# A change to a kernel

A Trainium2 kernel in Tile for eight cores. Each change is traced through the code before it is run; then its result is given, and at the end why.

## The inputs

From the reference program:

~~~python
kernel_name = 'mk_xattn_seq_d1_seqx_r4_edb9d5'
~~~

The reference program's inputs, by name, type and shape, before any split over the cores:

~~~text
x: bfloat16 [8, 256, 256]
ctx_1024: bfloat16 [8, 256, 256]
mask_BxSxS2_fk0: bfloat16 [8, 256, 256]
L0_xattn_Wq: bfloat16 [256, 256]
L0_xattn_bq: bfloat16 [256]
L0_xattn_Wk: bfloat16 [256, 256]
L0_xattn_bk: bfloat16 [256]
L0_xattn_Wv: bfloat16 [256, 256]
L0_xattn_bv: bfloat16 [256]
L0_xattn_Wo: bfloat16 [256, 256]
L0_xattn_bo: bfloat16 [256]
L0_xattn_Wg: bfloat16 [256, 256]
L0_xattn_bg: bfloat16 [256]
L0_xattn_W1: bfloat16 [1024, 256]
L0_xattn_b1: bfloat16 [1024]
L0_xattn_W2: bfloat16 [256, 1024]
L0_xattn_b2: bfloat16 [256]
L0_xattn_g1: bfloat16 [256]
L0_xattn_be1: bfloat16 [256]
L0_xattn_g2: bfloat16 [256]
L0_xattn_be2: bfloat16 [256]
~~~

## The kernel

This version passes the check below.

~~~python
from contextlib import ExitStack
import concourse.bass as bass
import concourse.tile as tile
from concourse import mybir
from concourse.masks import make_identity
from concourse.libnrt import CoreAddress, get_dma_mask_from_physical
from concourse.replica_groups import logical_to_physical_core_id
F32 = mybir.dt.float32
BF = mybir.dt.bfloat16
ACT = mybir.ActivationFunctionType
ALU = mybir.AluOpType
ENG = mybir.EngineType
PFX = "L0_xattn_"
GROUPS = [list(range(8))]
LOW, MIN_RC, MAX_RC = 1.0e-34, 1.0e-34, 1.0e33
SHIFT = -74.0
def mask_to_rank0(rank):
    return get_dma_mask_from_physical(logical_to_physical_core_id(rank, 0), logical_to_physical_core_id(0, 0))
def input_shard_spec():
    b = (("core_a", "core_b", "hbm"), None, None)
    return {"x": b, "ctx_1024": b, "mask_BxSxS2_fk0": b}
def kernel(tc, ins, outs):
    nc = tc.nc
    out = outs[0]
    W = {k: ins[PFX + k] for k in ("Wq", "bq", "Wk", "bk", "Wv", "bv", "Wo", "bo", "Wg", "bg", "W1", "b1", "W2", "b2", "g1", "be1", "g2", "be2")}
    with ExitStack() as st:
        cp = st.enter_context(tc.sbuf_pool(name="const", bufs=1))
        wk = st.enter_context(tc.sbuf_pool(name="work", bufs=2))
        pp = st.enter_context(tc.sbuf_pool(name="pexp", bufs=4))
        ps = st.enter_context(tc.psum_pool(name="ps", bufs=1))
        res = cp.tile([128, 2, 256], BF, name="res")
        with tc.manual_schedule(engines={ENG.Pool, ENG.PE, ENG.Activation, ENG.DVE}):
            last, good, redo = compute(nc, tc, ins, W, cp, wk, pp, ps, res)
        tc.hold_ready_signals(GROUPS, behind=last.ins)
        res2 = cp.tile([128, 2, 256], BF, name="res2")
        ok = nc.values_load(good[0:1, 0:1], min_val=0, max_val=1)
        with tc.If(ok < 1):
            redo(res2)
        fine = nc.values_load(good[0:1, 0:1], engines=(ENG.Pool, ENG.SP), min_val=0, max_val=1)
        with tc.If(fine < 1):
            nc.sync.dma_start(out=res[:], in_=res2[:])
        every = [cp.tile([128, 8, 256], BF, name=f"every{s}") for s in range(2)]
        n_inc = sum(bin(mask_to_rank0(r)).count("1") for r in range(1, 8))
        with tc.collective(replica_groups=GROUPS, shared_outs=[e[:] for e in every], sems=2) as cc:
            for arm in tc.SwitchCoreId([ENG.Pool, ENG.SP], n=512):
                rank = arm.logical % 8
                if rank == 0:
                    cc.wait_entry_barrier(synchronizes=[e[:] for e in every])
                    nc.sync.dma_start(out=out[0].rearrange("(s p) d -> p s d", p=128), in_=res[:])
                    for s in range(2):
                        cc.wait_inc(cc.sems[s], n_inc, acquire=[every[s][:]])
                        nc.sync.dma_start(out=out[1:8, s * 128:(s + 1) * 128, :].rearrange("b p d -> p b d"), in_=every[s][:, 1:8, :])
                else:
                    base = arm.logical - rank
                    tp = logical_to_physical_core_id(base, arm.node_id_4)
                    tgt = CoreAddress.from_physical(tp)
                    for s in range(2):
                        cc.remote_dma(every[s][:, rank, :], res[:, s, :], remote_sem=cc.sems[s], pid=tgt.pnc, routing_id=tgt.rid,
                                      dma_engine_mask=get_dma_mask_from_physical(arm.pa.phys, tp))
def compute(nc, tc, ins, W, cp, wk, pp, ps, res):
    V, A, P, T = nc.vector, nc.scalar, nc.gpsimd, nc.tensor
    mm = T.matmul
    x_sb = cp.tile([128, 2, 256], BF, name="x_sb")
    nc.sync.dma_start(out=x_sb[:, 0, :], in_=ins["x"][0, :128, :])
    A.dma_start(out=x_sb[:, 1, :], in_=ins["x"][0, 128:, :])
    m_sb = cp.tile([128, 2, 256], BF, name="m_sb")
    nc.sync.dma_start(out=m_sb[:], in_=ins["mask_BxSxS2_fk0"][0].rearrange("(s p) t -> p s t", p=128))
    A.preload_act_table_set("natural_log_exp_and_others")
    WT = {}
    for n, src, kk, oo in (("Wq", W["Wq"][:, :], 2, 256), ("Wk", W["Wk"][:, :], 2, 256), ("Wv", W["Wv"][:, :], 2, 256), ("Wo", W["Wo"][:, :], 2, 256),
                           ("ctx", ins["ctx_1024"][0], 2, 256), ("Wg", W["Wg"][:, :], 2, 256), ("W1", W["W1"][:, :], 2, 1024)):
        WT[n] = cp.tile([128, kk, oo], BF, name=n + "T")
        nc.sync.dma_start_transpose(out=WT[n][:], in_=src)
    count = [0]
    def bank(i, shape, dt, name):
        count[0] += 1
        return ps.tile(shape, dt, name=f"{name}_{count[0]}", offset=int(2048 * i))
    z = cp.tile([128, 128], BF, name="z")
    V.memset(z[:], 0.0)
    def keep_busy(*widths, b=0):
        wps = bank(b, [128, 4, 128], F32, "wps")
        for w in widths:
            mm(wps[:, :w, :], lhsT=z[:], rhs=z[:, None, :].to_broadcast([128, w, 128]), start=True, stop=True)
    keep_busy(4, 4, 4, 4, 4, 4, 2)
    iot = cp.tile([128, 8], mybir.dt.int32, name="iot")
    P.iota(iot[:], pattern=[[-16, 8]], base=0, channel_multiplier=1)
    par = [cp.tile([6 + 6 * g, 128], BF, name=f"par{g}") for g in range(2)]
    bt = cp.tile([128, 1792], BF, name="bt")
    V.memset(bt[:], 0.0)
    BO = {"bv": 0, "bo": 256, "b2": 512, "b1": 768}
    rows = {"g1": (0, 0), "be1": (0, 2), "bq": (0, 4), "g2": (1, 0), "be2": (1, 2), "b1": (1, 4)}
    def load_par(n):
        g, r = rows[n]
        P.dma_start(out=par[g][r:r + W[n].shape[0] // 128, :], in_=W[n][:].rearrange("(k p) -> k p", p=128))
    def load_bias(n):
        P.dma_start(out=bt[0:1, BO[n]:BO[n] + W[n].shape[0]], in_=W[n][:].rearrange("(o d) -> o d", o=1))
    for n in ("g1", "be1", "bq"):
        load_par(n)
    ident = cp.tile([128, 128], BF, name="ident")
    make_identity(nc, ident[:])
    va = cp.tile([128, 2, 16, 17], BF, name="va")
    low = cp.tile([128, 8, 17], BF, name="low")
    def pool_loads(names):
        for n in names:
            if n == "bg":
                P.dma_start(out=bt[1:2, 256:512], in_=W["bg"][:].rearrange("(o d) -> o d", o=1))
            elif n in rows:
                load_par(n)
            else:
                load_bias(n)
    def pool_constants():
        P.memset(va[:, :, :, 16:17], 1.0)
        P.memset(low[:], 0.0)
        P.memset(low[0:1, :, 16:17], LOW)
    pool_loads(("bv",))
    pm = cp.tile([128, 8], F32, name="pm")
    ge = cp.tile([128, 8], F32, name="ge")
    V.tensor_scalar(ge[:], iot[:], 0, None, op0=ALU.is_ge)
    V.tensor_scalar(pm[:], iot[:], 15, None, op0=ALU.is_le)
    V.tensor_tensor(pm[:], pm[:], ge[:], op=ALU.mult)
    par2 = cp.tile([128, 2], F32, name="par2")
    V.tensor_reduce(par2[:], pm[:].rearrange("p (g e) -> p e g", e=2), axis=mybir.AxisListType.X, op=ALU.add)
    c_neg1e9 = cp.tile([128, 1], F32, name="c_neg1e9")
    V.memset(c_neg1e9[:], -1.0e9)
    c_eps = cp.tile([128, 1], F32, name="c_eps")
    V.memset(c_eps[:], 1e-5)
    ones = cp.tile([128, 128], BF, name="ones")
    V.memset(ones[:], 1.0)
    sel2 = cp.tile([128, 128], BF, name="sel2")
    def bias(ps, n):
        mm(ps, lhsT=sel2[:], rhs=bt[:, BO[n]:BO[n] + 256], start=True, stop=False)
    def biasT(ps, n, o, first):
        mm(ps, lhsT=bt[:, BO[n] + o:BO[n] + o + 128], rhs=sel2[:, :ps.shape[-1]], start=first, stop=False)
    mv = cp.tile([128, 2, 2], F32, name="mv1")
    st1 = cp.tile([128, 2, 6], F32, name="st1")
    rstd1 = cp.tile([128, 2, 1], F32, name="rstd1")
    def ln1_stats(s):
        V.bn_stats(st1[:, s, :], x_sb[:, s, :])
    def ln1_aggr(s):
        V.bn_aggr(mv[:, s, :], st1[:, s, :])
        A.activation(rstd1[:, s, :], mv[:, s, 1:2], ACT.Ln, bias=c_eps[:], scale=1.0)
    def ln1_exp(s):
        A.activation(rstd1[:, s, :], rstd1[:, s, :], ACT.Exp, scale=-0.5)
    mneg = cp.tile([128, 2, 256], BF, name="mneg")
    ln1_stats(0)
    V.tensor_scalar(sel2[:], iot[:, 0:1].to_broadcast([128, 128]), 1, None, op0=ALU.is_le)
    ln1_aggr(0)
    ln1_exp(0)
    ln1_stats(1)
    ln1_aggr(1)
    V.tensor_scalar(mneg[:], m_sb[:], -1.0, 4.0e9, op0=ALU.add, op1=ALU.mult)
    pool_loads(("bo", "bg", "g2", "be2", "b1"))
    for n in ("b1", "b2"):
        nc.sync.dma_start(out=bt[0:1, BO[n]:BO[n] + W[n].shape[0]], in_=W[n][:].rearrange("(o d) -> o d", o=1))
    WT["W2"] = cp.tile([128, 8, 256], BF, name="W2T")
    nc.sync.dma_start_transpose(out=WT["W2"][:], in_=W["W2"][:, :])
    pool_constants()
    wT = cp.tile([128, 2, 256], BF, name="wT")
    mT_ps = bank(4, [128, 2, 256], BF, "mT_ps")
    def turn_mask(q):
        for t in range(2):
            T.transpose(mT_ps[:, t, q * 128:(q + 1) * 128], m_sb[:, q, t * 128:(t + 1) * 128], ident[:])
    turn_mask(0)
    w0 = cp.tile([128, 2], BF, name="w0")
    A.activation(w0[:], mT_ps[:, :, 0], ACT.Exp, bias=c_neg1e9[:], scale=1.0e9)
    ln1_exp(1)
    prm = [cp.tile([128, 6 + 6 * g], F32, name=f"prm{g}") for g in range(2)]
    pps = [None, None]
    def tr_prm(g):
        n = par[g].shape[0]
        pps[g] = bank(5 - g, [128, n], BF, "pps")
        T.transpose(pps[g][:], par[g][:], ident[:n, :n])
    def make_prm(g):
        if g == 0:
            A.activation(prm[g][:], pps[g][:], ACT.Identity)
        else:
            V.tensor_copy(prm[g][:], pps[g][:])
    def col(n, i):
        g, r = rows[n]
        return prm[g][:, r + i:r + i + 1]
    keep_busy(2)
    tr_prm(0)
    xh = cp.tile([128, 2, 256], BF, name="xh")
    psT = [[bank(6 - 4 * s + k, [128, 128], BF, "psT") for k in range(2)] for s in range(2)]
    xnT = cp.tile([128, 2, 256], BF, name="xnT")
    kT = cp.tile([128, 2, 256], BF, name="kT")
    qm = cp.tile([128, 2, 2, 256], BF, name="qm")
    def ln1(s):
        V.tensor_scalar(xh[:, s, :], x_sb[:, s, :], mv[:, s, 0:1], rstd1[:, s, :], op0=ALU.subtract, op1=ALU.mult)
    def ln1_turn(s):
        for k in range(2):
            T.transpose(psT[s][k][:], xh[:, s, k * 128:(k + 1) * 128], ident[:])
    def ln1_evac(s):
        A.activation(xnT[:, 0, s * 128:(s + 1) * 128], psT[s][0][:], ACT.Identity, bias=col("be1", 0), scale=col("g1", 0))
        V.tensor_scalar(xnT[:, 1, s * 128:(s + 1) * 128], psT[s][1][:], col("g1", 1), col("be1", 1), op0=ALU.mult, op1=ALU.add)
    def proj(o, n, m, ss=slice(0, 256)):
        for k in range(2):
            mm(o, lhsT=WT[n][:, k, m * 128:(m + 1) * 128], rhs=xnT[:, k, ss], start=(k == 0), stop=(k == 1))
    def proj_k(o, m, ss=slice(0, 256), start=True, stop=False):
        for k in range(2):
            mm(o, lhsT=WT["Wk"][:, k, m * 128:(m + 1) * 128], rhs=xnT[:, k, ss], start=start and k == 0, stop=stop and k == 1)
    def mean_off(o, m, start=False, stop=True):
        for k in range(2):
            mm(o, lhsT=WT["Wk"][:, k, m * 128:(m + 1) * 128], rhs=xm[:, k:k + 1].to_broadcast([128, o.shape[-1]]),
               start=start and k == 0, stop=stop and k == 1)
    zs = bank(0, [128, 1], F32, "zs")
    xs = bank(1, [128, 2], F32, "xs")
    rz = cp.tile([128, 1], F32, name="rz")
    xg = cp.tile([128, 2], F32, name="xg")
    xm = cp.tile([128, 2], BF, name="xm")
    ln1(0)
    ln1_turn(0)
    V.tensor_scalar(w0[:], w0[:], 1.0e-6, None, op0=ALU.max)
    for t in range(2):
        mm(zs[:], lhsT=ones[:], rhs=w0[:, t:t + 1], start=(t == 0), stop=(t == 1))
    ln1(1)
    for k in range(2):
        for t in range(2):
            mm(xs[:, k:k + 1], lhsT=xh[:, t, k * 128:(k + 1) * 128], rhs=w0[:, t:t + 1], start=(t == 0), stop=(t == 1))
    ln1_turn(1)
    turn_mask(1)
    make_prm(0)
    V.reciprocal(rz[:], zs[:])
    ln1_evac(0)
    V.scalar_tensor_tensor(xg[:], xs[:], rz[:], prm[0][:, 0:2], op0=ALU.mult, op1=ALU.mult)
    ln1_evac(1)
    V.scalar_tensor_tensor(xm[:], xg[:], -1.0, prm[0][:, 2:4], op0=ALU.mult, op1=ALU.subtract)
    A.activation(wT[:, :, 0:128], mT_ps[:, :, 0:128], ACT.Exp, bias=c_neg1e9[:], scale=1.0e9)
    q00 = bank(0, [128, 128], F32, "q")
    q1 = bank(7, [128, 256], F32, "q")
    k0 = [bank((5, 1)[t], [128, 128], F32, "k") for t in range(2)]
    k1 = bank(6, [128, 256], F32, "k")
    proj(q00[:], "Wq", 0, slice(0, 128))
    def make_qm(m, q, s0, n):
        V.scalar_tensor_tensor(qm[:, m, :, s0:s0 + n], q[:, None, :].to_broadcast([128, 2, n]), col("bq", m),
                               par2[:, :, None].to_broadcast([128, 2, n]), op0=ALU.add, op1=ALU.mult)
    make_qm(0, q00, 0, 128)
    proj_k(k0[0][:], 0, slice(0, 128))
    proj_k(k0[1][:], 0, slice(128, 256))
    for t in range(2):
        mean_off(k0[t][:], 0)
    proj(q1[:], "Wq", 1)
    proj_k(k1[:], 1)
    vps = bank(7, [128, 2, 256], F32, "v_")
    def make_v(t):
        bias(vps[:, t, :], "bv")
        for k in range(2):
            mm(vps[:, t, :], lhsT=xnT[:, k, t * 128:(t + 1) * 128], rhs=WT["Wv"][:, k, :], start=False, stop=(k == 1))
    A.activation(kT[:, 0, 0:128], k0[0][:], ACT.Identity)
    V.tensor_copy(kT[:, 0, 128:256], k0[1][:])
    A.activation(wT[:, :, 128:256], mT_ps[:, :, 128:256], ACT.Exp, bias=c_neg1e9[:], scale=1.0e9)
    make_qm(1, q1, 0, 256)
    scs, pvs, pw = {}, {}, {}
    ON_PE = (1, 3, 7)
    SPLIT = {7: (5, 7)}
    PAIR = (2, 0, 2, 5, 0, 2, 0)
    def scores(*pieces):
        for c, i in pieces:
            scs.setdefault(c, [None, None])
            if c in SPLIT:
                scs[c][i] = bank(SPLIT[c][i], [128, 2, 2, 128], F32, "sc")[:]
            elif i == 0:
                sc = bank(PAIR[c], [128, 2, 2, 2, 128], F32, "sc")
                scs[c] = [sc[:, 0], sc[:, 1], sc]
        for t in range(2):
            for c, i in pieces:
                s, m, r = c // 4, c % 4 // 2, 64 * (c % 2) + 32 * i
                mm(scs[c][i][:, t], lhsT=kT[r:r + 32, m, t * 128:(t + 1) * 128], rhs=qm[r:r + 32, m, :, s * 128:(s + 1) * 128],
                   start=c not in ON_PE or t == 0, stop=c not in ON_PE)
    def mask_on_pe(c, halves=(0, 1)):
        s = c // 4
        for i in halves:
            for t in range(2):
                mm(scs[c][i][:, t], lhsT=mneg[:, s, t * 128:(t + 1) * 128], rhs=ident[:, None, :].to_broadcast([128, 2, 128]),
                   start=False, stop=(t == 1))
    def fill(s, n):
        for _ in range(n):
            mm(X[s]["pr"][:], lhsT=z[:], rhs=x_sb[:, s, :], start=False, stop=False)
    def expo(c):
        pw[c] = pp.tile([128, 2, 4, 128], BF, name="p")
        if c in SPLIT:
            for i in range(2):
                A.activation(pw[c][:, :, 2 * i:2 * i + 2], scs[c][i], ACT.Exp, bias=SHIFT, scale=0.25)
        else:
            A.activation(pw[c][:].rearrange("p t (i e) s -> p i t (e s)", i=2), scs[c][2][:].rearrange("p i t e s -> p i t (e s)"),
                         ACT.Exp, bias=SHIFT, scale=0.25)
    masked = {}
    def mul(c, ts=slice(0, 2), eng=V, js=slice(0, 4)):
        if c not in masked:
            masked[c] = pp.tile([128, 2, 4, 128], BF, name="pw")
        w, s = masked[c], c // 4
        return eng.tensor_tensor(w[:, ts, js], pw[c][:, ts, js], wT[:, ts, None, s * 128:(s + 1) * 128].to_broadcast(
            [128, ts.stop - ts.start, js.stop - js.start, 128]), op=ALU.mult)
    def pv0(s, half):
        t = bank(((7, 6), (2, 0))[s][half], [128, 8, 17], F32, "pv")
        mm(t[:], lhsT=sel2[:], rhs=low[:], start=True, stop=False)
        pvs[s, half] = t[:]
    def pvm(c, js=range(4), ts=(0, 1), end=True):
        s, c4 = c // 4, c % 4
        p = masked.get(c, pw[c])
        for j in js:
            for t in ts:
                h = 4 * c4 + j
                last = end and j == 3 and t == 1 and c4 % 2 == 1
                mm(pvs[s, h // 8][:, h % 8, :], lhsT=p[:, t, j, :], rhs=va[:, t, h, :], start=False, stop=last)
    X = [{}, {}]
    def pre(s, half):
        ss = slice(s * 128, (s + 1) * 128)
        if half == 0:
            X[s]["pr"] = bank(4 - s, [128, 256], F32, "pr")
            bias(X[s]["pr"][:], "bo")
            mm(X[s]["pr"][:], lhsT=ident[:], rhs=x_sb[:, s, :], start=False, stop=False)
        else:
            for k in range(2):
                mm(X[s]["pr"][:], lhsT=WT["ctx"][:, k, ss], rhs=WT["Wg"][:, k, :], start=False, stop=False)
    def norm(s, halves=(0, 1), between=lambda: None):
        if 0 in halves:
            X[s]["o"] = wk.tile([128, 16, 16], BF, name="o")
            X[s]["rc"] = wk.tile([128, 16, 1], F32, name="rc")
        o, rc = X[s]["o"], X[s]["rc"]
        pieces = [(slice(8 * i, 8 * i + 8), pvs[s, i]) for i in halves]
        for hs, pv in pieces:
            V.reciprocal(rc[:, hs], pv[:, :, 16:17])
            between()
            V.tensor_tensor(o[:, hs], pv[:, :, 0:16], rc[:, hs].to_broadcast([128, hs.stop - hs.start, 16]), op=ALU.mult)
    def oT(s, ks=(0, 1)):
        if 0 in ks:
            X[s]["oT_ps"] = [None, None]
            X[s]["oT"] = wk.tile([128, 2, 128], BF, name="oT")
            if s == 0:
                X[s]["oT_both"] = bank(6, [128, 2, 128], BF, "oT_ps")
        of = X[s]["o"][:].rearrange("p h d -> p (h d)")
        for k in ks:
            X[s]["oT_ps"][k] = X[s]["oT_both"][:, k, :] if s == 0 else bank((2, 0)[k], [128, 128], BF, "oT_ps")[:]
            T.transpose(X[s]["oT_ps"][k], of[:, k * 128:(k + 1) * 128], ident[:])
    def oT_evac(s, ks=(0, 1)):
        if s == 0:
            V.tensor_copy(X[s]["oT"][:], X[s]["oT_both"][:])
            return
        for k in ks:
            if k == 0:
                A.activation(X[s]["oT"][:, k], X[s]["oT_ps"][k], ACT.Identity)
            else:
                V.tensor_copy(X[s]["oT"][:, k], X[s]["oT_ps"][k])
    def wo(s, ks=(0, 1)):
        for k in ks:
            mm(X[s]["pr"][:], lhsT=X[s]["oT"][:, k, :], rhs=WT["Wo"][:, k, :], start=False, stop=(k == 1))
    def stats(s):
        st6 = X[s]["st6"] = wk.tile([128, 6], F32, name="st6")
        V.bn_stats(st6[:], X[s]["pr"][:])
    def aggr(s):
        X[s]["mv"] = wk.tile([128, 2], F32, name="mv2")
        V.bn_aggr(X[s]["mv"][:], X[s]["st6"][:])
    def rstd(s):
        r = X[s]["rstd"] = wk.tile([128, 1], F32, name="rstd")
        A.activation(r[:], X[s]["mv"][:, 1:2], ACT.Ln, bias=c_eps[:], scale=1.0)
        A.activation(r[:], r[:], ACT.Exp, scale=-0.5)
    def center(s):
        t = X[s]["t2c"] = wk.tile([128, 256], BF, name="t2c")
        if s == 0:
            nm = wk.tile([128, 1], F32, name="nm")
            P.tensor_scalar(nm[:], X[s]["mv"][:, 0:1], -1.0, None, op0=ALU.mult)
            A.activation(t[:], X[s]["pr"][:], ACT.Identity, bias=nm[:], scale=1.0)
        else:
            for k in range(2):
                kc = slice(k * 128, (k + 1) * 128)
                V.tensor_scalar(t[:, kc], X[s]["pr"][:, kc], X[s]["mv"][:, 0:1], None, op0=ALU.subtract)
    def diag(s):
        d = X[s]["dg"] = wk.tile([128, 128], BF, name="dg")
        V.tensor_scalar(d[:], ident[:], X[s]["rstd"][:], None, op0=ALU.mult)
    def lT(s):
        X[s]["lT_ps"] = [None, None]
        for k in range(2):
            X[s]["lT_ps"][k] = bank((7, 5)[k], [128, 128], F32, "lT")[:]
            mm(X[s]["lT_ps"][k], lhsT=X[s]["t2c"][:, k * 128:(k + 1) * 128], rhs=X[s]["dg"][:], start=True, stop=True)
    def lT_evac(s):
        l = X[s]["lT"] = [wk.tile([128, 128], BF, name=f"lTs{k}") for k in range(2)]
        A.activation(l[0][:], X[s]["lT_ps"][0], ACT.Identity, bias=col("be2", 0), scale=col("g2", 0))
        V.tensor_scalar(l[1][:], X[s]["lT_ps"][1], col("g2", 1), col("be2", 1), op0=ALU.mult, op1=ALU.add)
    PIECES = [(b, range(2 * i, 2 * i + 2)) for i, b in enumerate((6, 1, 2, 0))], [(b, range(f, f + 1)) for f, b in enumerate((6, 1, 2, 0, 7, 5, 6, 1))]
    def hidden(s, i):
        if i == 0:
            X[s]["hp"], X[s]["hT"] = {}, {}
        b, fs = PIECES[s][i]
        X[s]["hp"][i] = bank(b, [128, len(fs), 128], F32, "hp")[:]
        X[s]["hT"][i] = wk.tile([128, len(fs), 128], BF, name=f"hT{s}_{i}")
    def ffn1_bias(s, i):
        hidden(s, i)
        for j, f in enumerate(PIECES[s][i][1]):
            biasT(X[s]["hp"][i][:, j, :], "b1", f * 128, j == 0)
    def ffn1(s, i, ks=(0, 1)):
        if s == 1:
            hidden(s, i)
        fs = PIECES[s][i][1]
        for j, f in enumerate(fs):
            for k in ks:
                mm(X[s]["hp"][i][:, j, :], lhsT=WT["W1"][:, k, f * 128:(f + 1) * 128], rhs=X[s]["lT"][k][:],
                   start=(s == 1 and k == 0), stop=(k == 1 and f == fs[-1]))
    def relu(s, i, on_act):
        h, t = X[s]["hp"][i], X[s]["hT"][i]
        b1 = col("b1", i)
        if s == 0 and on_act:
            A.activation(t[:], h, ACT.Relu)
        elif s == 0:
            V.tensor_scalar(t[:], h, 0.0, None, op0=ALU.max)
        elif on_act:
            A.activation(t[:, 0, :], h[:, 0, :], ACT.Relu, bias=b1, scale=1.0)
        else:
            V.tensor_scalar(t[:, 0, :], h[:, 0, :], b1, 0.0, op0=ALU.add, op1=ALU.max)
    def ffn2_bias(s):
        mm(X[s]["pr"][:], lhsT=sel2[:], rhs=bt[:, BO["b2"]:BO["b2"] + 256], start=False, stop=False, skip_group_check=True)
    def ffn2(s, i, last=False):
        for j, f in enumerate(PIECES[s][i][1]):
            mm(X[s]["pr"][:], lhsT=X[s]["hT"][i][:, j, :], rhs=WT["W2"][:, f, :], start=False,
               stop=(last and f == PIECES[s][i][1][-1]), skip_group_check=True)
    def final(s, res=res):
        A.activation(res[:, s, :], X[s]["pr"][:], ACT.Identity)
    off = cp.tile([128, 2, 16], BF, name="off")
    good = cp.tile([1, 1], mybir.dt.int32, name="good")
    def check(s):
        r = X[s]["rc"][:].rearrange("p h o -> p (h o)")
        c = wk.tile([128, 16], F32, name="clamped")
        P.tensor_scalar(c[:], r, MIN_RC, MAX_RC, op0=ALU.max, op1=ALU.min)
        return P.tensor_tensor(off[:, s, :], c[:], r, op=ALU.subtract)
    def verdict():
        n = bank(5, [128, 32], F32, "n")
        mm(n[:], lhsT=ones[:], rhs=off[:].rearrange("p s h -> p (s h)"), start=True, stop=True)
        tot = wk.tile([1, 1], F32, name="tot")
        def decide():
            V.tensor_reduce(tot[:], n[0:1, :], axis=mybir.AxisListType.X, op=ALU.add)
            P.tensor_scalar(good[:], tot[:], 0.0, None, op0=ALU.is_equal)
        return decide
    def redo(res2):
        bk = wk.tile([2, 128], BF, name="bk")
        nc.sync.dma_start(out=bk[:], in_=W["bk"][:].rearrange("(k p) -> k p", p=128))
        bps = bank(0, [128, 2], BF, "bps")
        T.transpose(bps[:], bk[:], ident[:2, :2])
        bkc = wk.tile([128, 2], F32, name="bkc")
        V.tensor_copy(bkc[:], bps[:])
        kf = wk.tile([128, 2, 256], BF, name="kf")
        for m in range(2):
            k_ = bank(1 + m, [128, 256], F32, "kf")
            for k in range(2):
                mm(k_[:], lhsT=WT["Wk"][:, k, m * 128:(m + 1) * 128], rhs=xnT[:, k, :], start=(k == 0), stop=(k == 1))
            V.tensor_scalar(kf[:, m, :], k_[:], bkc[:, m:m + 1], None, op0=ALU.add)
        for s in range(2):
            pv = bank(7, [128, 16, 17], F32, "pv")
            pvs[s, 0], pvs[s, 1] = pv[:, 0:8], pv[:, 8:16]
            for c in range(4):
                sc = bank(2 * (c % 2), [128, 4, 256], F32, "scx")
                for j in range(4):
                    h = 4 * c + j
                    mm(sc[:, j, :], lhsT=qm[h % 8 // 2 * 32:h % 8 // 2 * 32 + 32, h // 8, h % 2, s * 128:(s + 1) * 128],
                       rhs=kf[h % 8 // 2 * 32:h % 8 // 2 * 32 + 32, h // 8, :], start=(j % 2 == 0), stop=False)
                for j in range(4):
                    mm(sc[:, j, :], lhsT=ident[:], rhs=mneg[:, s, :], start=False, stop=(j % 2 == 1))
                nmax = wk.tile([128, 4], F32, name="nmax")
                V.tensor_reduce(nmax[:], sc[:], axis=mybir.AxisListType.X, op=ALU.max)
                V.tensor_scalar(nmax[:], nmax[:], -0.25, None, op0=ALU.mult)
                p = wk.tile([128, 4, 256], BF, name="pf")
                pT_ps = bank(4 + c % 2, [128, 2, 4, 128], BF, "pT")
                for j in range(4):
                    A.activation(p[:, j, :], sc[:, j, :], ACT.Exp, bias=nmax[:, j:j + 1], scale=0.25)
                    for t in range(2):
                        T.transpose(pT_ps[:, t, j, :], p[:, j, t * 128:(t + 1) * 128], ident[:])
                pw[0] = wk.tile([128, 2, 4, 128], BF, name="pTs")
                V.tensor_copy(pw[0][:], pT_ps[:])
                for j in range(4):
                    h = 4 * c + j
                    for t in range(2):
                        mm(pv[:, h, :], lhsT=pw[0][:, t, j, :], rhs=va[:, t, h, :], start=(h == 0 and t == 0), stop=(h == 15 and t == 1))
            rest(s, res2)
    def rest(s, res2):
        X[s] = {}
        norm(s)
        pre(s, 0)
        pre(s, 1)
        oT(s)
        oT_evac(s)
        wo(s)
        stats(s)
        aggr(s)
        rstd(s)
        center(s)
        diag(s)
        lT(s)
        lT_evac(s)
        for i in range(len(PIECES[s])):
            if s == 0:
                ffn1_bias(s, i)
            ffn1(s, i)
            relu(s, i, True)
        ffn2_bias(s)
        for i in range(len(PIECES[s])):
            ffn2(s, i, i == len(PIECES[s]) - 1)
        final(s, res2)
    T0, T1 = slice(0, 1), slice(1, 2)
    scores((0, 0), (0, 1))
    expo(0)
    scores((1, 0), (1, 1))
    mean_off(k1[:], 1)
    q01 = bank(4, [128, 128], F32, "q")
    proj(q01[:], "Wq", 0, slice(128, 256))
    mask_on_pe(1)
    expo(1)
    V.tensor_copy(kT[:, 1, :], k1[:])
    make_qm(0, q01, 128, 128)
    make_v(0)
    scores((2, 0), (2, 1), (3, 0), (3, 1))
    expo(2)
    mul(0, T1, P)
    mul(0, T0)
    tr_prm(1)
    make_prm(1)
    make_v(1)
    V.tensor_copy(va[:, :, :, 0:16], vps[:].rearrange("p t (h d) -> p t h d", d=16))
    mask_on_pe(3)
    expo(3)
    pre(0, 0)
    scores((4, 0), (4, 1))
    expo(4)
    pv0(0, 0)
    pvm(0)
    pvm(1)
    mul(2)
    norm(0, (0,))
    scores((5, 0), (5, 1))
    expo(5)
    pv0(0, 1)
    pvm(2)
    pvm(3)
    norm(0, (1,))
    pre(0, 1)
    mul(4, T1, P)
    mul(4, T0)
    scores((6, 0), (6, 1), (7, 0), (7, 1))
    expo(6)
    oT(0)
    oT_evac(0)
    mask_on_pe(7)
    expo(7)
    wo(0)
    mul(5)
    stats(0)
    mul(6, T1, P, slice(2, 4))
    mul(6, T0)
    aggr(0)
    mul(6, T1, V, slice(0, 2))
    pv0(1, 0)
    pvm(4)
    pre(1, 0)
    pvm(5)
    ffn1_bias(0, 0)
    pv0(1, 1)
    pvm(6, ts=(0,))
    pvm(7, (0, 1))
    pvm(6, ts=(1,))
    rstd(0)
    center(0)
    check(0)
    norm(1, (0,))
    pvm(7, (2, 3))
    pre(1, 1)
    oT(1, (0,))
    oT_evac(1, (0,))
    norm(1, (1,), between=lambda: diag(0))
    last = check(1)
    ffn1_bias(0, 1)
    lT(0)
    oT(1, (1,))
    oT_evac(1, (1,))
    lT_evac(0)
    ffn1_bias(0, 2)
    ffn2_bias(0)
    wo(1)
    ffn1(0, 0, (0,))
    ffn1(0, 1, (0,))
    decide = verdict()
    stats(1)
    aggr(1)
    decide()
    ffn1(0, 0, (1,))
    relu(0, 0, True)
    rstd(1)
    ffn1(0, 1, (1,))
    center(1)
    relu(0, 1, True)
    ffn1_bias(0, 3)
    ffn1(0, 2)
    diag(1)
    relu(0, 2, False)
    ffn1(0, 3)
    relu(0, 3, True)
    ffn2(0, 0)
    ffn2_bias(1)
    lT(1)
    lT_evac(1)
    ffn2(0, 1)
    ffn2(0, 3)
    ffn2(0, 2, True)
    final(0)
    for i in range(8):
        ffn1(1, i)
        relu(1, i, i % 2 == 1)
    for i in range(8):
        ffn2(1, i, i == 7)
    final(1)
    return last, good, redo
~~~

## The check

Each version is built for the chip and then run in the instruction-level simulator with its race detector on. The run must end, and the outputs must be finite and agree with the reference within bounds. A version can fail by a data race, a semaphore race, a deadlock, NaN or inf, wrong values, a read of memory that it has not written, or a refusal by the build. The simulator fills memory that was never written with NaN and refuses most reads of bytes that still belong to an earlier tile. Tile gives a tile its slot at its first write; tiles of one tag take their slots in the order in which the code first writes them, while other ready work may be reordered; a deadlock over slots is found when the kernel is built.

## Change 1, to the kernel above

~~~diff
--- before.py
+++ after.py
@@ -64,8 +64,8 @@
     nc.sync.dma_start(out=x_sb[:, 0, :], in_=ins["x"][0, :128, :])
     A.dma_start(out=x_sb[:, 1, :], in_=ins["x"][0, 128:, :])
     m_sb = cp.tile([128, 2, 256], BF, name="m_sb")
-    nc.sync.dma_start(out=m_sb[:], in_=ins["mask_BxSxS2_fk0"][0].rearrange("(s p) t -> p s t", p=128))
     A.preload_act_table_set("natural_log_exp_and_others")
+    A.dma_start(out=m_sb[:], in_=ins["mask_BxSxS2_fk0"][0].rearrange("(s p) t -> p s t", p=128))
     WT = {}
     for n, src, kk, oo in (("Wq", W["Wq"][:, :], 2, 256), ("Wk", W["Wk"][:, :], 2, 256), ("Wv", W["Wv"][:, :], 2, 256), ("Wo", W["Wo"][:, :], 2, 256),
                            ("ctx", ins["ctx_1024"][0], 2, 256), ("Wg", W["Wg"][:, :], 2, 256), ("W1", W["W1"][:, :], 2, 1024)):
@@ -84,11 +84,11 @@
     keep_busy(4, 4, 4, 4, 4, 4, 2)
     iot = cp.tile([128, 8], mybir.dt.int32, name="iot")
     P.iota(iot[:], pattern=[[-16, 8]], base=0, channel_multiplier=1)
-    par = [cp.tile([6 + 6 * g, 128], BF, name=f"par{g}") for g in range(2)]
+    par = [cp.tile([n, 128], BF, name=f"par{g}") for g, n in enumerate((4, 12, 2))]
     bt = cp.tile([128, 1792], BF, name="bt")
     V.memset(bt[:], 0.0)
     BO = {"bv": 0, "bo": 256, "b2": 512, "b1": 768}
-    rows = {"g1": (0, 0), "be1": (0, 2), "bq": (0, 4), "g2": (1, 0), "be2": (1, 2), "b1": (1, 4)}
+    rows = {"g1": (0, 0), "be1": (0, 2), "bq": (2, 0), "g2": (1, 0), "be2": (1, 2), "b1": (1, 4)}
     def load_par(n):
         g, r = rows[n]
         P.dma_start(out=par[g][r:r + W[n].shape[0] // 128, :], in_=W[n][:].rearrange("(k p) -> k p", p=128))
@@ -118,14 +118,16 @@
     V.tensor_scalar(ge[:], iot[:], 0, None, op0=ALU.is_ge)
     V.tensor_scalar(pm[:], iot[:], 15, None, op0=ALU.is_le)
     V.tensor_tensor(pm[:], pm[:], ge[:], op=ALU.mult)
-    par2 = cp.tile([128, 2], F32, name="par2")
-    V.tensor_reduce(par2[:], pm[:].rearrange("p (g e) -> p e g", e=2), axis=mybir.AxisListType.X, op=ALU.add)
+    par_eo = cp.tile([128, 2], F32, name="par_eo")
+    V.tensor_reduce(par_eo[:], pm[:].rearrange("p (g e) -> p e g", e=2), axis=mybir.AxisListType.X, op=ALU.add)
     c_neg1e9 = cp.tile([128, 1], F32, name="c_neg1e9")
     V.memset(c_neg1e9[:], -1.0e9)
     c_eps = cp.tile([128, 1], F32, name="c_eps")
     V.memset(c_eps[:], 1e-5)
     ones = cp.tile([128, 128], BF, name="ones")
     V.memset(ones[:], 1.0)
+    over = cp.tile([128, 1], BF, name="over")
+    V.memset(over[:], -1.0 / 128)
     sel2 = cp.tile([128, 128], BF, name="sel2")
     def bias(ps, n):
         mm(ps, lhsT=sel2[:], rhs=bt[:, BO[n]:BO[n] + 256], start=True, stop=False)
@@ -156,25 +158,23 @@
     nc.sync.dma_start_transpose(out=WT["W2"][:], in_=W["W2"][:, :])
     pool_constants()
     wT = cp.tile([128, 2, 256], BF, name="wT")
-    mT_ps = bank(4, [128, 2, 256], BF, "mT_ps")
+    mq_ps = bank(4, [128, 514], BF, "mq_ps")
+    mT_ps = mq_ps[:, 0:512].rearrange("p (t s) -> p t s", t=2)
     def turn_mask(q):
         for t in range(2):
             T.transpose(mT_ps[:, t, q * 128:(q + 1) * 128], m_sb[:, q, t * 128:(t + 1) * 128], ident[:])
-    turn_mask(0)
-    w0 = cp.tile([128, 2], BF, name="w0")
-    A.activation(w0[:], mT_ps[:, :, 0], ACT.Exp, bias=c_neg1e9[:], scale=1.0e9)
     ln1_exp(1)
-    prm = [cp.tile([128, 6 + 6 * g], F32, name=f"prm{g}") for g in range(2)]
-    pps = [None, None]
+    prm = [cp.tile([128, par[g].shape[0]], F32, name=f"prm{g}") for g in range(3)]
+    pps = [None, None, None]
     def tr_prm(g):
         n = par[g].shape[0]
-        pps[g] = bank(5 - g, [128, n], BF, "pps")
-        T.transpose(pps[g][:], par[g][:], ident[:n, :n])
+        pps[g] = mq_ps[:, 512:514] if g == 2 else bank(5 - g, [128, n], BF, "pps")[:]
+        T.transpose(pps[g], par[g][:], ident[:n, :n])
     def make_prm(g):
         if g == 0:
-            A.activation(prm[g][:], pps[g][:], ACT.Identity)
+            A.activation(prm[g][:], pps[g], ACT.Identity)
         else:
-            V.tensor_copy(prm[g][:], pps[g][:])
+            V.tensor_copy(prm[g][:], pps[g])
     def col(n, i):
         g, r = rows[n]
         return prm[g][:, r + i:r + i + 1]
@@ -186,13 +186,16 @@
     kT = cp.tile([128, 2, 256], BF, name="kT")
     qm = cp.tile([128, 2, 2, 256], BF, name="qm")
     def ln1(s):
-        V.tensor_scalar(xh[:, s, :], x_sb[:, s, :], mv[:, s, 0:1], rstd1[:, s, :], op0=ALU.subtract, op1=ALU.mult)
+        for kc in (slice(0, 128), slice(128, 256)):
+            V.tensor_scalar(xh[:, s, kc], x_sb[:, s, kc], mv[:, s, 0:1], rstd1[:, s, :], op0=ALU.subtract, op1=ALU.mult)
     def ln1_turn(s):
         for k in range(2):
             T.transpose(psT[s][k][:], xh[:, s, k * 128:(k + 1) * 128], ident[:])
-    def ln1_evac(s):
-        A.activation(xnT[:, 0, s * 128:(s + 1) * 128], psT[s][0][:], ACT.Identity, bias=col("be1", 0), scale=col("g1", 0))
-        V.tensor_scalar(xnT[:, 1, s * 128:(s + 1) * 128], psT[s][1][:], col("g1", 1), col("be1", 1), op0=ALU.mult, op1=ALU.add)
+    def ln1_evac(s, k):
+        if k == 0:
+            A.activation(xnT[:, 0, s * 128:(s + 1) * 128], psT[s][0][:], ACT.Identity, bias=col("be1", 0), scale=col("g1", 0))
+        else:
+            V.tensor_scalar(xnT[:, 1, s * 128:(s + 1) * 128], psT[s][1][:], col("g1", 1), col("be1", 1), op0=ALU.mult, op1=ALU.add)
     def proj(o, n, m, ss=slice(0, 256)):
         for k in range(2):
             mm(o, lhsT=WT[n][:, k, m * 128:(m + 1) * 128], rhs=xnT[:, k, ss], start=(k == 0), stop=(k == 1))
@@ -203,28 +206,24 @@
         for k in range(2):
             mm(o, lhsT=WT["Wk"][:, k, m * 128:(m + 1) * 128], rhs=xm[:, k:k + 1].to_broadcast([128, o.shape[-1]]),
                start=start and k == 0, stop=stop and k == 1)
-    zs = bank(0, [128, 1], F32, "zs")
     xs = bank(1, [128, 2], F32, "xs")
-    rz = cp.tile([128, 1], F32, name="rz")
-    xg = cp.tile([128, 2], F32, name="xg")
     xm = cp.tile([128, 2], BF, name="xm")
     ln1(0)
     ln1_turn(0)
-    V.tensor_scalar(w0[:], w0[:], 1.0e-6, None, op0=ALU.max)
-    for t in range(2):
-        mm(zs[:], lhsT=ones[:], rhs=w0[:, t:t + 1], start=(t == 0), stop=(t == 1))
+    for k in range(2):
+        mm(xs[:, k:k + 1], lhsT=xh[:, 0, k * 128:(k + 1) * 128], rhs=over[:], start=True, stop=True)
     ln1(1)
+    ln1_turn(1)
+    turn_mask(0)
+    make_prm(0)
+    ln1_evac(0, 0)
+    ln1_evac(0, 1)
     for k in range(2):
-        for t in range(2):
-            mm(xs[:, k:k + 1], lhsT=xh[:, t, k * 128:(k + 1) * 128], rhs=w0[:, t:t + 1], start=(t == 0), stop=(t == 1))
-    ln1_turn(1)
-    turn_mask(1)
-    make_prm(0)
-    V.reciprocal(rz[:], zs[:])
-    ln1_evac(0)
-    V.scalar_tensor_tensor(xg[:], xs[:], rz[:], prm[0][:, 0:2], op0=ALU.mult, op1=ALU.mult)
-    ln1_evac(1)
-    V.scalar_tensor_tensor(xm[:], xg[:], -1.0, prm[0][:, 2:4], op0=ALU.mult, op1=ALU.subtract)
+        V.tensor_scalar(xm[:, k:k + 1], xs[:, k:k + 1], col("g1", k), col("be1", k), op0=ALU.mult, op1=ALU.subtract)
+    ln1_evac(1, 0)
+    ln1_evac(1, 1)
+    tr_prm(2)
+    make_prm(2)
     A.activation(wT[:, :, 0:128], mT_ps[:, :, 0:128], ACT.Exp, bias=c_neg1e9[:], scale=1.0e9)
     q00 = bank(0, [128, 128], F32, "q")
     q1 = bank(7, [128, 256], F32, "q")
@@ -233,14 +232,15 @@
     proj(q00[:], "Wq", 0, slice(0, 128))
     def make_qm(m, q, s0, n):
         V.scalar_tensor_tensor(qm[:, m, :, s0:s0 + n], q[:, None, :].to_broadcast([128, 2, n]), col("bq", m),
-                               par2[:, :, None].to_broadcast([128, 2, n]), op0=ALU.add, op1=ALU.mult)
+                               par_eo[:, :, None].to_broadcast([128, 2, n]), op0=ALU.add, op1=ALU.mult)
     make_qm(0, q00, 0, 128)
-    proj_k(k0[0][:], 0, slice(0, 128))
-    proj_k(k0[1][:], 0, slice(128, 256))
     for t in range(2):
+        proj_k(k0[t][:], 0, slice(t * 128, (t + 1) * 128))
         mean_off(k0[t][:], 0)
+    turn_mask(1)
     proj(q1[:], "Wq", 1)
     proj_k(k1[:], 1)
+    mean_off(k1[:], 1)
     vps = bank(7, [128, 2, 256], F32, "v_")
     def make_v(t):
         bias(vps[:, t, :], "bv")
@@ -278,7 +278,11 @@
             mm(X[s]["pr"][:], lhsT=z[:], rhs=x_sb[:, s, :], start=False, stop=False)
     def expo(c):
         pw[c] = pp.tile([128, 2, 4, 128], BF, name="p")
-        if c in SPLIT:
+        if c == 0:
+            for t in range(2):
+                A.activation(pw[c][:, t].rearrange("p (i e) s -> p i (e s)", i=2), scs[c][2][:, :, t].rearrange("p i e s -> p i (e s)"),
+                             ACT.Exp, bias=SHIFT, scale=0.25)
+        elif c in SPLIT:
             for i in range(2):
                 A.activation(pw[c][:, :, 2 * i:2 * i + 2], scs[c][i], ACT.Exp, bias=SHIFT, scale=0.25)
         else:
@@ -498,7 +502,6 @@
     scores((0, 0), (0, 1))
     expo(0)
     scores((1, 0), (1, 1))
-    mean_off(k1[:], 1)
     q01 = bank(4, [128, 128], F32, "q")
     proj(q01[:], "Wq", 0, slice(128, 256))
     mask_on_pe(1)
~~~

### Trace

1. The diff, hunk by hunk.
   - The `m_sb` load moves from the `nc.sync` queue to `A.dma_start`, after `A.preload_act_table_set`.
   - `par` becomes three tiles of 4, 12 and 2 rows; `bq` moves to `(2, 0)`.
   - The tile `par2` is renamed `par_eo`; a new `over` [128,1] BF holds -1/128.
   - `mT_ps` becomes a view of `mq_ps` [128,514] BF in bank 4; early `turn_mask(0)`, `w0` and its Exp go; `prm` and `pps` get three entries, with `pps[2]` as columns 512:514 of `mq_ps`.
   - `ln1` is cut into two column halves; `ln1_evac` takes `k`.
   - `zs`, `rz`, `xg` go; `xs` now comes from `over`; `xm` is made by one `tensor_scalar` per k; `tr_prm(2)` and `make_prm(2)` are added.
   - `proj_k` and `mean_off` of `k0` are interleaved; `turn_mask(1)` moves later, and `mean_off(k1)` moves up.
   - `expo(0)` becomes two activations, one per t.

2. `m_sb` load. `A.dma_start(out=m_sb[:], ...)` writes the same bytes of the same tile, no transpose and no cast. The Trainium skill's DMA page puts plain DMAs from ACT on HWDGE, so the operand is legal. Its readers (`mneg` on DVE, the two `turn_mask` calls on PE) come later in the code, and Tile derives their waits on it. An ordinary DMA beside the transposing ones needs nothing. Closed.

3. Parameter rows. g1 has 256/128 = 2 rows, so `par[0]` rows 0:2 are g1 and 2:4 are be1, all 4. `par[1]` has g2 0:2, be2 2:4, b1 4:12, all 12. `par[2]` has bq 0:2. No row stays unwritten when `tr_prm` reads the whole tile. `prm[g]` takes `par[g].shape[0]` columns, so `col("bq", 1)` is `prm[2][:, 1:2]`, inside it. Does the name `par2` collide with the old selector? The f-string now makes a tile "par2", and the selector became `par_eo`; its one reader, `make_qm`, reads `par_eo`. Closed by that line.

4. `mq_ps`. 514 × 2 = 1028 bytes, inside the 2048-byte bank. `mq_ps[:, 0:512].rearrange("p (t s) -> p t s", t=2)` gives [128,2,256], as before. `pps[2]` starts at byte 1024 and holds two bf16 values, one aligned word. The Trainium skill's PSUM page warns that 2-byte transposes write in pairs as 4-byte words: here each count is even (128 or 2), and each start is a multiple of 4 bytes, so no neighbour is touched. A transpose also clears the written bits of the bank, but nothing accumulates in `mq_ps`; data stay. Output dtype equals input dtype, BF. `T.transpose(pps[g], par[g][:], ident[:n, :n])` with n = 2 takes [2,128] to [128,2]. `pps[g]` is an access pattern for every g, and both branches of `make_prm` drop the old `[:]`. Closed.

5. Engines meeting in bank 4. PE writes `turn_mask(0)`, then `tr_prm(2)`; DVE reads columns 512:514 in `make_prm(2)`; ACT reads `mT_ps[:, :, 0:128]`; PE writes `turn_mask(1)`; ACT reads 128:256. Can the DVE read and the ACT read collide, being reads of disjoint columns? All are accesses to one tile, and Tile tracks dependencies by bank and serializes two engines on one bank of a tensor. The ACT read of 128:256 stands in the code after `turn_mask(1)`, so it does not see unwritten bytes. No race.

6. Bank turnover under the fixed order, as a deadlock needs a later tile first written before an earlier one's last access.
   - Bank 0: `wps`, then `q00` (read by `make_qm(0, q00...)`), then `scores(1)` on banks 0-1. In order.
   - Bank 1: `xs` is last read by the `xm` lines; `k0[1]` is written after, and copied to `kT` before `scores(1)`.
   - Banks 2-3: `psT[1]` is read by `ln1_evac(1, 0)` and `(1, 1)` before `scores(0)`.
   - Bank 4: `mq_ps` ends with the second `wT` Exp, before `q01`; `q01` is read by `make_qm(0, q01...)` before `tr_prm(1)` writes its tile; that is copied before `pre(0, 0)`.
   - Bank 5: `pps[0]` is read by `make_prm(0)`, then `k0[0]`, then `scores(3)` on 5-6.
   - Bank 6: `psT[0][0]`, then `k1`, read by the `kT[:, 1, :]` copy ahead of `scores(3)`.
   - Bank 7: `psT[0][1]`, `q1`, `vps`; `make_qm(1, q1...)` precedes `make_v(0)`.
   No inversion, so the slots close without a cycle.

7. Accumulation flags. `xs[:, 0:1]` and `xs[:, 1:2]` are each one complete matmul with start and stop. The second start clears bits of bank 1, but column 0 already holds its finished value and takes no further add. For `k0[t]`, `proj_k` starts at k = 0, and `mean_off` ends with stop; the two t live in banks 5 and 1. `k1` gets `proj_k(k1[:], 1)`, then `mean_off(k1[:], 1)` with start False, in bank 6, alone. The old later `mean_off(k1[:], 1)` is deleted, so the offset is added once. Closed.

8. First writes of new reads. `over` is set by `V.memset` before the `xs` matmuls. `xh[:, 0, :]` is written whole by two halves 0:128 and 128:256. `prm[0]` is made before `ln1_evac(0, 0)`, and both `xm` columns are written before `mean_off`. `prm[2]` is made before the first `make_qm`. `w0`, `zs`, `rz`, `xg` have no remaining reader. `V.tensor_scalar(xm...)` has one PSUM tensor and two F32 pointer scalars, which meets the Vector page's same-dtype rule. Closed.

9. Sign and meaning of `xm`. Before: xg·(-1) - be1, that is minus the weighted mean of the normalized tokens. Now `xs` = -(mean of xh over tokens 0..127), and mult by g1 then subtract be1 gives -(mean·g1 + be1). Same sign; -1/128 is a power of two, exact in BF. Adding Wk·xm to every key adds one constant per query and head, and softmax cancels it.

10. Range without the row-0 weights. Does losing them break rows with few keys? exp(-74) is about 7.3e-33. The row sum includes LOW = 1e-34, and `check` flags a reciprocal above 1e33, that is when the permitted scores are about 2 or more below the offset. The old choice protected row 0; the new one can let a sparse row fall under. Then `off` is nonzero, `good` is 0, and `redo` recomputes with a per-row maximum, no `xm`, reading `xnT`, `qm`, `va`, `mneg`, all still written whole. Just above the threshold LOW costs up to 10% in one head, a term diluted by projection and residual. Overflow needs exponents beyond about +162, less likely with keys centred on a mean. The mask's contents and the bounds are not printed, so this stays a small numeric risk.

11. `expo(0)`. `scs[0][2]` is [128, i, t, e, s]; `[:, :, t]` leaves [128,2,2,128], merged to [128,2,256] with e·s contiguous. The output `pw[0][:, t]` is [128,4,128], viewed as (i e) to [128,2,256]. For t = 0 and t = 1 the two writes cover all 1024 elements, with j = 2i + e as before. `mul(0, T1, P)` and `mul(0, T0)` follow both. Closed.

12. Weighing. Memory, order, flags and shapes close. The riskiest new access is the `bq` pair sharing bank 4 with the mask; it is closed by `pps[g] = mq_ps[:, 512:514]` being part of one tracked tile, aligned and of even length. The remaining doubt is numeric, from the offset that ignores the mask, and the `check`/`redo` pair covers it. The forecast is a pass.

Verdict before the run: it passes the check (chance of passing: 86 in 100).

### Result

The version passed the check.

## Why change 1 passed

A near version deadlocked:

~~~text
concourse.bass_interp.DeadlockException: Deadlock detected!
Tile par2_162 (needed by I-163, InstTensorReduce from kernel.py::122) is waiting for a slot of tag 'par2' (without tag= or offset=, a tile's tag is its name) of pool 'const' (bufs=1); all of that tag's slots are held by par2_143.
If the tiles on a line above must be live at the same time, raise bufs= for their tag or give some of them another tag.
Core 0, ins I-165, InstMemset from kernel.py::124 deadlocked waiting for instruction I-163, InstTensorReduce from kernel.py::122 to start in instruction I-165
[cut]
~~~

From that version to this one:

~~~diff
--- before.py
+++ after.py
@@ -119,6 +119,6 @@
     V.tensor_scalar(pm[:], iot[:], 15, None, op0=ALU.is_le)
     V.tensor_tensor(pm[:], pm[:], ge[:], op=ALU.mult)
-    par2 = cp.tile([128, 2], F32, name="par2")
-    V.tensor_reduce(par2[:], pm[:].rearrange("p (g e) -> p e g", e=2), axis=mybir.AxisListType.X, op=ALU.add)
+    par_eo = cp.tile([128, 2], F32, name="par_eo")
+    V.tensor_reduce(par_eo[:], pm[:].rearrange("p (g e) -> p e g", e=2), axis=mybir.AxisListType.X, op=ALU.add)
     c_neg1e9 = cp.tile([128, 1], F32, name="c_neg1e9")
     V.memset(c_neg1e9[:], -1.0e9)
@@ -233,5 +233,5 @@
     def make_qm(m, q, s0, n):
         V.scalar_tensor_tensor(qm[:, m, :, s0:s0 + n], q[:, None, :].to_broadcast([128, 2, n]), col("bq", m),
-                               par2[:, :, None].to_broadcast([128, 2, n]), op0=ALU.add, op1=ALU.mult)
+                               par_eo[:, :, None].to_broadcast([128, 2, n]), op0=ALU.add, op1=ALU.mult)
     make_qm(0, q00, 0, 128)
     for t in range(2):
~~~

The fragile place is a name. The list `par = [cp.tile([n, 128], BF, name=f"par{g}") ...` now has three entries, so it makes a tile called `par2` in `const`, a pool with `bufs=1`. The parity selector bore that same name before the change. Here it is `par_eo = cp.tile([128, 2], F32, name="par_eo")`, and `make_qm` reads `par_eo`, so each tile has its own tag and slot.

The near version kept the old selector name. Its message states the rule: without `tag=` or `offset=`, a tile's tag is its name. `par2_162`, needed by the tensor reduce I-163, waits for the only slot, held by `par2_143`. The memset I-165 then waits for I-163 to start.

The holder is likely the bq row tile, whose last reader is the transpose in `tr_prm(2)`. That stands after the `xh` transposes, which need the `ln1` work that DVE does after the reduce. Under `manual_schedule` the slot could not be freed in time; the message does not print this half of the cycle. Before the change only `par0` and `par1` came from the list, so the selector's name was safe.

The other risk, `pps[2]` beside the mask, holds because both are views of one tile, `mq_ps`, with columns 512:514 apart from 0:512.

On a chip. No chip run of this version is shown, and a pass in the simulator leaves that open.

The trace in hindsight. The forecast was right. Step 3 decided it: it asked whether the f-string's `par2` collides with the selector and closed it on `par_eo` and its one reader, which is exactly what the near version lacked. Step 6 covers PSUM banks; the SBUF tag is closed in step 3. Recounted: 514 × 2 = 1028 bytes, exp(-74) about 7.3e-33, and LOW against a 1e-33 sum is 10%. Step 10 left the mask's contents and the bounds open, as they are not printed; the pass settles that doubt for the test's inputs. It does not show whether `redo` ran.

To carry over. When a change lengthens a list of tiles named by an f-string, check each new name against every other tile name in that pool, because without tag= or offset= equal names share one tag's slots.
